# A change to a kernel

A Trainium2 kernel in raw Bass for eight cores. Each change is traced through the code before it is run; then its result is given, and at the end why.

## The inputs

From the reference program:

~~~python
kernel_name = 'mk_conv_attn_hybrid_d2_conv_nchw96_83e6d9'
~~~

The reference program's inputs, by name, type and shape, before any split over the cores:

~~~text
x: float32 [8, 96, 56, 56]
L0_conv_w_qkv: float32 [288, 96]
L0_conv_b_qkv: float32 [288]
L0_conv_w_dm: float32 [49, 64, 7, 7]
L0_conv_b_dm: float32 [49]
L0_conv_bias_table: float32 [49, 3]
L0_conv_w_proj: float32 [96, 96]
L0_conv_b_proj: float32 [96]
L1_attn_Wqkv: float32 [96, 288]
L1_attn_bqkv: float32 [288]
L1_attn_Wff: float32 [96, 96]
L1_attn_bff: float32 [96]
L1_ffn_W1: float32 [384, 96]
L1_ffn_b1: float32 [384]
L1_ffn_W2: float32 [96, 384]
L1_ffn_b2: float32 [96]
~~~

## The kernel

This version passes the check below. Parts that the changes do not touch are left out, as marked.

~~~python
import concourse.bass as bass
from concourse import mybir
from contextlib import ExitStack
F32, F32R, BF16 = mybir.dt.float32, mybir.dt.float32r, mybir.dt.bfloat16
F16, F8 = mybir.dt.float16, mybir.dt.float8e5
ALU = mybir.AluOpType
ACT = mybir.ActivationFunctionType
AX = mybir.AxisListType
CORES = 8
C, H, W = 96, 56, 56
N = H * W
NH, HD, WIN = 3, 32, 7
NO = WIN * WIN
PAD = WIN // 2
HP, WP = H + 2 * PAD, W + 2 * PAD
CA = C + 1
ROWS2 = H // 2
ROWP = HP // 2
NP = 7
TILES = 15
PN = ROWP * TILES
XN = HP * TILES
MN = ROWS2 * (W // 4)
YT = 4
ZERO, HALF, TWO, MTWO, ONE, MONE, INF = range(NP)
GROUPS = (2, 2, 2, 2, 2, 2, 1)
GSCALE = (-1.0 / 2, 32.0 / 45, 1.0 / 36, -1.0 / 60, -1.0 / 3, 1.0 / 9, 1.0)
XF_OPS = 12
XF_READY = (3, 2, 5, 6, 9, 10, 12)
XF_FREE = (2, 4, 6, 7)
COMB_READY = {HALF: 5, TWO: 10, MTWO: 12, ONE: 17, MONE: 19}
RAW = ((0, 8), (8, 16), (16, 24), (24, 31))
KH = 2 * HD
WSLOTS = 8
KDVE = (MTWO, MONE, INF)
KACT = (ZERO, HALF, TWO, ONE)
LAST_EV = 8
LAST_LG = 3
T = 4
TAPS_OF = {"P": (0, 4), "Q": (4, 3), "R": (7, 4)}
XT = 11
QK_ROWS = ((0, 9), (9, 8))
T = 4
QW = T + WIN - 1
NQ = QW * QW
NB1 = W // T
NB = NB1 * NB1
HB = NB // 2
UNITS = NH * 4
SEG, LEAD = 131, 30
NCH = 7
CP = N // NCH
CB = NB // NCH
SR = CP // W + 2 * PAD
VR = 6
QUADS = NB // 4
ZG = 4
ZSUB = [(0, 2), (2, 4), (4, 6), (6, 7)]
STRIPS = 5
PT = CP // 4
LH, LD = 6, 16
FF = 3
CHAIN = 4
NW = 16
AV = (("value_sum", 0, 0), ("windows", 0, 2), ("windows", 0, 3), ("project", 1), ("tok_split", 2),
      ("value_sum", 0, 1), ("tok_n", 2), ("residual", 1), ("windows", -1, 0), ("value_sum", 0, 2), ("tok_t", 1),
      ("value_sum", 0, 3), ("windows", -1, 1), ("gram", 2))
ONCE = {0: [("soft_max", UNITS - 2)], 1: [("soft_exp", UNITS - 2)], 2: [("probs", UNITS - 2)],
        3: [("soft_max", UNITS - 1)], 4: [("soft_exp", UNITS - 1), ("strip", 5)], 6: [("probs", UNITS - 1)],
        8: [("strip", 6)]}
SLOT = (("ln2_n", 1), ("attn", 0), ("hidden", 2, 0), ("ln2", 0), ("q_bf16", 1), ("hidden", 2, 1),
        ("hidden", 2, 2), ("ffn_out", 3), ("xq", 1), ("ffn_bias", 3))
def group_of_quad(q):
    return q // 7 * ZG + (q % 7) // 2
def order():
    out = [("single", ZERO), ("w", ZERO)] + [("raw", 0, n) for n in range(4)] + [("comb", HALF), ("xf", 0, 0), ("qk", 0, 0)]
    out += [("w", HALF), ("qk", 0, 1)]
    early = {(0, 0): [("comb", TWO), ("xf", 0, 1)], (0, 1): [("comb", MTWO)], (0, 2): [("comb", ONE)],
             (0, 3): [("comb", MONE)], (0, 5): [("xf", 1, 0)], (0, 6): [("xf", 1, 1)],
             (1, 5): [("xf", 2, 1)]}
    late = {(0, 1): [("xf", 0, 2)], (0, 2): [("xf", 0, 3), ("bias",), ("single", INF)], (0, 3): [("raw", 1, 0), ("raw", 1, 1)],
            (0, 4): [("raw", 1, 2), ("raw", 1, 3)], (0, 6): [("xf", 1, 2)], (1, 0): [("xf", 1, 3)],
            (1, 2): [("raw", 2, 0), ("raw", 2, 1)], (1, 3): [("raw", 2, 2), ("raw", 2, 3)], (1, 4): [("xf", 2, 0)],
            (1, 6): [("xf", 2, 2)], (2, 0): [("xf", 2, 3)], (2, 4): [("strip", 0), ("strip", 1)]}
    prep = 0
    for h in range(NH):
        for k in range(NP):
            out.append(("conv", h, k, 0))
            out += early.get((h, k), [])
            if h or k:
                out.append(("evac", h - (k == 0), (k - 1) % NP))
            if h and k < 4:
                out.append(("soft_max", 4 * h - 4 + k))
            if GROUPS[k] == 2:
                out.append(("conv", h, k, 1))
            ahead = NP * h + k + 2
            if h == 0 and k + 2 < NP:
                out.append(("w", k + 2))
            if ahead < NP * NH:
                out.append(("qk", *divmod(ahead, NP)))
            out += late.get((h, k), [])
            if h and k < 4:
                out.append(("soft_exp", 4 * h - 4 + k))
            if h and 1 <= k < 5:
                out.append(("probs", 4 * h - 5 + k))
            if h == 1 and k == 0:
                out.append(("quantise",))
            elif h and prep < 11:
                out.append(("prep", prep))
                prep += 1
            if h == NH - 1 and k == 6:
                out.append(("windows", 0))
    out += [("evac", NH - 1, INF)]
    out += [("strip", t) for t in range(2, 5)]
    g = UNITS - 4
    out += [("soft_max", g), ("soft_max", g + 1), ("windows", 1), ("soft_exp", g), ("probs", g), ("windows", 2), ("windows", 3),
            ("soft_exp", g + 1), ("probs", g + 1)]
    for k in range(NCH + 2):
        for what, behind, *m in AV:
            t = k - behind
            if 0 <= t < NCH:
                if what == "windows":
                    out += [("windows", t * 7 + q) for q in range(*ZSUB[m[0]]) if t * 7 + q >= 4]
                elif what == "value_sum":
                    out += [("value_sum", t * ZG + m[0])] + ONCE.get(t * ZG + m[0], [])
                else:
                    out.append((what, t, *m))
    out.append(("gram_sum",))
    out += [("chain", c) for c in range(CHAIN)]
    for k in range(NCH + 3):
        for what, behind, *m in SLOT:
            if what == "attn":
                out += [("attn", t) for t in (range(2) if k == 0 else (k + 1,)) if t < NCH]
            elif 0 <= k - behind < NCH:
                out.append((what, k - behind, *m))
    return out
ORDER = order()
def build(nc, x_d, w_qkv, b_qkv, w_dm, b_dm, table, w_proj, b_proj, wqkv1, bqkv1, wff, bff,
          w1, b1, w2, b2, out_d):
    ctx = ExitStack()
    with ctx:
        def sb(name, shape, dt=F32):
            return ctx.enter_context(nc.sbuf_tensor(name, shape, dt))
        x_img = x_d.rearrange("b c h w -> (b c) (h w)")
        out_img = out_d.rearrange("b c h w -> (b c) (h w)")
        PS = [ctx.enter_context(nc.psum_tensor(f"bank{b}", [128, 512], F32)) for b in range(8)]
        conv_ps = (PS[0], PS[1])
        raw_ps = (PS[2], PS[5])
        wt_ps = (PS[3], PS[4])
        pt_ps = PS[4]
        prep_ps = PS[7]
        win_ps, z_ps = (PS[2], PS[1], PS[0]), PS[6:8]
        proj_ps, tok1_ps, gram_ps = PS[5], PS[3], PS[4]
        tok_t_ps = PS[5]
        token_ps, attn_ps = (PS[3], PS[0]), (PS[6], PS[7])
        hid_ps, y_ps = (PS[5], PS[4], PS[1]), PS[2]
        ident = sb("ident", [128, 128])
        identb = sb("identb", [128, 128], BF16)
        x1 = sb("x1", [C, N])
        xp = sb("xp", [CA, HP * WP])
        ws = sb("ws", [128, 1576])
        lg = sb("lg", [2 * NO, T, MN])
        ev = sb("ev", [2 * NO, 7, MN])
        ex = sb("ex", [HB, 2, 8, NO])
        exw = sb("exw", [HB, 4, T * (SEG + 1)])
        ah = sb("ah", [128, NB, NH * T * T], F16)
        al = sb("al", [128, NB, NH * T * T], F16)
        gst = sb("gst", [C, NCH, 6]); gmv = sb("gmv", [C, 2]); gdv = sb("gdv", [C, 4])
        tst = sb("tst", [PT, 2, 4, 6]); tmv = sb("tmv", [PT, 2, 4, 2]); trs = sb("trs", [PT, 2, 4])
        mx = sb("mx", [HB, 2, 8]); sm = sb("sm", [HB, 2, 8]); rs = sb("rs", [HB, 8])
        mhalf = sb("mhalf", [128, 4])
        wqk = sb("wqk", [CA, NH, 2 * HD])
        wv = sb("wv", [C, CA])
        wpt = sb("wpt", [C, C])
        ph = sb("ph", [CA, NH, C])
        bo = sb("bo", [2 * NO, NH]); bdm = sb("bdm", [2 * NO, 1])
        bp = sb("bp", [C, 1])
        gmat = sb("gmat", [C, C])
        wa = sb("wa", [CA, 3 * C])
        wqt = sb("wqt", [C, CA])
        wf = sb("wf", [C, C])
        bfr = sb("bfr", [CA, C])
        mask = sb("mask", [C, C])
        m_m = sb("m_m", [CA, C])
        w1t = sb("w1t", [C, FF * 128], BF16)
        w2t = sb("w2t", [128, FF, C], BF16)
        b1q = sb("b1q", [128, FF]); b2q = sb("b2q", [C, 1])
        with ExitStack() as conv_ctx:
            dx = conv_ctx.enter_context(nc.sbuf_tensor("dx", [128, 6, PN], F32))
            gx = conv_ctx.enter_context(nc.sbuf_tensor("gx", [128, 4, PN], F32))
            rx = conv_ctx.enter_context(nc.sbuf_tensor("rx", [128, 2, PN], F32))
            pl = conv_ctx.enter_context(nc.sbuf_tensor("pl", [128, NP, PN], F32))
            qkh, qkl = (conv_ctx.enter_context(nc.sbuf_tensor(n, [128, NP, PN], F32R)) for n in ("qkh", "qkl"))
            wch, wcl = (conv_ctx.enter_context(nc.sbuf_tensor(n, [128, 2 * NP - 1, YT * 2 * NO], F32R))
                        for n in ("wch", "wcl"))
        vh = sb("vh", [NQ, VR, 4, 128], F16)
        vl = sb("vl", [NQ, VR, 4, 128], F16)
        strips = [sb(f"strip{t}", [CA, NB1 * SR * QW]) for t in range(STRIPS)]
        assert 2 * VR * 4 * 128 * 2 + 2 * NB1 * SR * QW * 4 <= (6 + 4 + 2 + NP) * PN * 4
        z_sb = sb("z_sb", [CA, 2, CB * NH * T * T])
        zx = sb("zx", [128, N])
        xo = sb("xo", [C, 2, CP])
        tok = sb("tok", [PT, 2, 4, CA])
        thl = sb("thl", [PT, 2, 4, 2, 128], F16)
        q8 = sb("q8", [PT, 4, C], F8)
        qb = sb("qb", [PT, 4, C], BF16)
        h16 = sb("h16", [128, 2, CP], F16)
# ... lines 208 to 232 left out
        names = """
         x_in0 x_in1 w_dm_in w_qk_in w_in const_ok dm_pad_ok wqk_pe wqk_ok wt_pe wch_ok wcl_ok one_ok comb_ok
         quant_ok quant_ok2 prep_pe prep_ok bias_ok
         gst_ok gn_st gn_mm gn_mean gn_var gn_var2 geps_ok gn_rs xn_ok xb_ok raw_mm raw_ok xf_ok
         qk_hi qk_lo conv_ok ev_act ev_free ev_ok lg_ok
# ... lines 238 to 243 left out
        S = {n: ctx.enter_context(nc.semaphore(n)) for n in names.split()}
        (x_in0, x_in1, w_dm_in, w_qk_in, w_in, const_ok, dm_pad_ok, wqk_pe, wqk_ok, wt_pe, wch_ok, wcl_ok, one_ok, comb_ok,
         quant_ok, quant_ok2, prep_pe, prep_ok, bias_ok,
         gst_ok, gn_st, gn_mm, gn_mean, gn_var, gn_var2, geps_ok, gn_rs, xn_ok, xb_ok, raw_mm, raw_ok, xf_ok,
         qk_hi, qk_lo, conv_ok, ev_act, ev_free, ev_ok, lg_ok,
# ... lines 249 to 256 left out
        N_CONST_GN, N_CONST_QK, N_CONST, N_WIN, N_ALL = 3, 9, 15, 17, 20
        xp_v = xp[:, :].rearrange("p (r c) -> p r c", c=WP)
        x1_rows = x1[:, :].rearrange("p (r c) -> p r c", c=W)
        XN_ROWS = ((0, 32), (32, H))
        def product(h, k):
            return NP * h + k
        def raw_bank(n):
            return raw_ps[n % 2]
        def conv_bank(gg):
            return conv_ps[gg % 2][0:2 * NO, 0:MN]
        def weight(k, grp):
            return 2 * k + grp
        def tap(x):
            return s_raw.rearrange("p (c y x) -> p y c x", y=WIN, x=WIN)[:, :, :, x]
        def mix(n):
            return s_mix[0:NO, n, :, :]
        def combined(k, grp):
            return s_w[0:NO, weight(k, grp) % WSLOTS, KH:KH * (WIN + 1)].rearrange("p (y c) -> p y c", c=KH)
        def wt_bank(k, grp):
            return wt_ps[weight(k, grp) % 2][:, 0:YT * 2 * NO]
        def diagonal(slot, vy):
            flat = exw[:, slot * 2 + vy, 0:T * (SEG + 1)]
            return flat.rearrange("p (x s) -> p x s", s=SEG + 1)[:, :, LEAD:LEAD + WIN * QW]\
                .rearrange("p x (i j) -> p x i j", j=QW)[:, :, :, 0:WIN]
        def unit(g):
            return g // 2 % 2, g // 4, g % 2
        def lt_bank(g):
            return PS[6] if g % 2 and g < UNITS - 2 else PS[3]
        def lg_v(g, x):
            half, h, a = unit(g)
            return lg[:, x, (2 * a + half) * HB:(2 * a + half + 1) * HB]
        def probs_v(t, g, vy):
            half, h, a = unit(g)
            n0 = h * T * T + (2 * a + vy) * T
            return t[0:NQ, half * HB:(half + 1) * HB, n0:n0 + T]
        def probs_bank(g, vy):
            return lt_bank(g) if vy else pt_ps
        def probs_ps(g, vy):
            return probs_bank(g, vy)[0:NQ, 0:T * HB].rearrange("p (b x) -> p b x", x=T)
        def win_v(q):
            return win_ps[q % 3][0:NQ, 0:4 * CA].rearrange("p (b c) -> p b c", c=CA)
        def strip_wait(e, t):
            e.wait_ge(strip_ok, t + 1)
        def run(stages):
            for what, *a in ORDER:
                if what in stages:
                    stages[what](*a)
        block = ctx.enter_context(nc.Block())
        @block.sync
        def _(e):
# ... lines 307 to 309 left out
            for dst, src in (
                    (s_qkv, w_qkv.rearrange("(m o) c -> o m c", m=3)),
                    (wqk[C:CA, :, 0:HD], b_qkv[0:C].rearrange("(a h o) -> a h o", a=1, h=NH)),
                    (wqk[C:CA, :, HD:2 * HD], b_qkv[C:2 * C].rearrange("(a h o) -> a h o", a=1, h=NH))):
                e.dma_start(dst, src, allow_slow_non_contiguous=True).then_inc(w_qk_in, 16)
            e.dma_start(s_raw, w_dm.rearrange("o c y x -> o (c y x)")).then_inc(w_dm_in, 16)
            for dst, src in (
# ... lines 317 to 325 left out
                    (wf[:, :], wff), (bfr[C:CA, :], bff.rearrange("(a o) -> a o", a=1))):
                e.dma_start(dst, src, allow_slow_non_contiguous=True).then_inc(w_in, 16)
            def ffn_out(t):
                e.wait_ge(o_ok, t + 1)
                e.dma_start(out_img[:, t * CP:(t + 1) * CP], xo[:, t % 2, :]).then_inc(out_ok[t % 2], 16)
            run({"ffn_out": ffn_out})
            for k in range(2):
                e.wait_ge(out_ok[k], 16 * ((NCH + 1 - k) // 2))
        @block.gpsimd
        def _(e):
            made = [0]
            def const(ins):
                ins.then_inc(const_ok, 1)
                made[0] += 1
                e.wait_ge(const_ok, made[0])
            def blocks(m, side):
                mv = m[:, :].rearrange("p (g r) -> p g r", r=side)
                const(e.affine_select(out=mv, in_=mv, compare_op=ALU.is_ge, fill=0.0, base=0,
                                      pattern=[[-side, C // side], [0, side]], channel_multiplier=1))
                const(e.affine_select(out=mv, in_=mv, compare_op=ALU.is_ge, fill=0.0, base=side - 1,
                                      pattern=[[side, C // side], [0, side]], channel_multiplier=-1))
            const(e.memset(gmat[:, :], 1.0 / 3))
            blocks(gmat, 3)
            assert made[0] == N_CONST_GN
            const(e.memset(ident[:, :], 0.0))
            const(e.affine_select(out=ident[:, :], in_=ident[:, :], compare_op=ALU.not_equal, fill=1.0, base=0,
                                  pattern=[[-1, 128]], channel_multiplier=1))
            const(e.memset(mhalf[:, :], -0.5))
            e.memset(xp[:, 0:PAD * WP + PAD], 0.0)
            e.memset(xp[:, (HP - PAD) * WP - PAD:HP * WP], 0.0)
            const(e.memset(bass.AP(xp, PAD * WP + PAD + W, [[HP * WP, CA], [WP, H - 1], [1, 2 * PAD]]), 0.0))
            const(e.memset(xp_v[C:CA, PAD:PAD + H, PAD:PAD + W], 1.0))
            const(e.memset(bass.AP(pl, INF * PN + TILES - 1, [[NP * PN, 128], [TILES, ROWP]]), 0.0))
            assert made[0] == N_CONST_QK
            e.wait_ge(gn_var2, 1)
            e.tensor_scalar(gdv[:, 3:4], gdv[:, 3:4], 1e-5, None, ALU.add).then_inc(geps_ok, 1)
            e.wait_ge(geps_ok, 1)
            e.tensor_tensor(gdv[:, 3:4], gdv[:, 3:4], mhalf[0:C, 0:1], ALU.pow).then_inc(gn_rs, 1)
            const(e.memset(exw[:, :, :], 0.0))
            const(e.tensor_copy(identb[:, :], ident[:, :]))
            const(e.memset(mask[:, :], float(LD) ** -0.5))
            blocks(mask, LD)
            const(e.memset(bfr[0:C, :], 0.0))
            assert made[0] == N_CONST
            def strip_part(t):
                if t == 0:
                    e.wait_ge(qk_lo, NP * NH)
                    const(e.memset(vh[:, :, :, CA:128], 0.0))
                    const(e.memset(vl[:, :, :, CA:128], 0.0))
                    assert made[0] == N_WIN
                elif 1 < t < STRIPS:
                    e.wait_ge(conv_ok, NP * NH)
                elif t >= STRIPS:
                    e.wait_ge(win_ok, 7 * (t - STRIPS + 1))
                src = bass.AP(xp, 2 * T * t * WP, [[HP * WP, CA], [T, NB1], [WP, SR], [1, QW]])
                dst = strip_buf[t % STRIPS].rearrange("p (b y x) -> p b y x", y=SR, x=QW)
                e.tensor_copy(dst, src).then_inc(strip_ok, 1)
                if t == 2:
                    const(e.memset(tok[:, :, :, C:CA], 1.0))
                    const(e.memset(thl[:, 0, :, :, CA:128], 0.0))
                    const(e.memset(thl[:, 1, :, :, CA:128], 0.0))
                    assert made[0] == N_ALL
            def rstd(n):
                e.wait_ge(mv_ok, n + 1)
                e.tensor_scalar(trs[:, n % 2, :], tmv[:, n % 2, :, 1], 1e-5, None, ALU.add).then_inc(eps_ok, 1)
                e.wait_ge(eps_ok, n + 1)
                e.tensor_tensor(trs[:, n % 2, :], trs[:, n % 2, :], mhalf[0:PT, :], ALU.pow).then_inc(trs_ok, 1)
            def tok_split(t):
                e.wait_ge(th_ok, t + 1)
                e.tensor_tensor(thl[:, t % 2, :, 1, 0:CA], tok[:, t % 2, :, :],
                                thl[:, t % 2, :, 0, 0:CA], ALU.subtract).then_inc(tl_ok, 1)
            def ffn_out(t):
                e.wait_ge(y16b_ok, t + 1)
                if t >= 2:
                    e.wait_ge(out_ok[t % 2], 16 * (t // 2))
                e.tensor_tensor(xo[:, t % 2, :], x1[:, t * CP:(t + 1) * CP], y16, ALU.add).then_inc(o_ok, 1)
            run({"strip": strip_part, "tok_t": rstd, "tok_split": tok_split,
                 "ln2": lambda t: rstd(NCH + t), "ffn_out": ffn_out})
        @block.tensor
        def _(e):
            e.wait_ge(const_ok, N_CONST_GN)
            e.wait_ge(gn_st, 1)
            e.matmul(raw_ps[1][0:C, 0:1], gmat[:, :], gmv[:, 0:1], start=True, stop=True).then_inc(gn_mm, 1)
            e.wait_ge(gn_var, 1)
            e.matmul(raw_ps[1][0:C, 0:1], gmat[:, :], gdv[:, 2:3], start=True, stop=True).then_inc(gn_mm, 1)
            e.wait_ge(const_ok, N_CONST_QK)
            e.wait_ge(w_qk_in, 16 * 3)
            for m in range(2):
                e.transpose(PS[6 + m][0:C, 0:C], s_qkv[:, m, :], ident[0:C, 0:C]).then_inc(wqk_pe, 1)
            def weights(k):
                if k in (ZERO, INF):
                    e.wait_ge(one_ok, 1 if k == ZERO else 2)
                    e.wait_ge(dm_pad_ok, 1)
                else:
                    e.wait_ge(comb_ok, COMB_READY[k])
                for grp in range(GROUPS[k]):
                    n = weight(k, grp)
                    if n >= 2:
                        e.wait_ge(wcl_ok, n - 1)
                    for yy in range(2 * YT):
                        last = e.transpose(wt_bank(k, grp)[:, yy * NO:(yy + 1) * NO],
                                           s_w[0:NO, n % WSLOTS, yy * KH:yy * KH + 2 * KH], ident[0:NO, 0:NO])
                    last.then_inc(wt_pe, 1)
            def raw(h, n):
                g = 4 * h + n
                if h == 0:
                    e.wait_ge(wqk_ok, 3)
                    e.wait_ge(gn_var2, 1)
                    e.wait_ge(xn_ok, 1 if n < 2 else 2)
                if g >= 2:
                    e.wait_ge(raw_ok, g - 1)
                r0, r1 = RAW[n]
                for f in range(2):
                    last = e.matmul(raw_bank(g)[64 * f:64 * f + 64, 0:(r1 - r0) * WP], wqk[:, h, :],
                                    xp_v[:, 2 * r0 + f:2 * r1:2, :], start=True, stop=True)
                last.then_inc(raw_mm, 1)
            def conv(h, k, part):
                gg = product(h, k)
                if part == 0:
                    if h == 0:
                        e.wait_ge(wcl_ok, weight(k, GROUPS[k] - 1) + 1)
                    e.wait_ge(qk_lo, gg + 1)
                    if k >= 2:
                        if k - 2 in KACT:
                            e.wait_ge(ev_act, len(KACT) * h + KACT.index(k - 2) + 1)
                        else:
                            e.wait_ge(ev_free, len(KDVE) * h + KDVE.index(k - 2) + 1)
                    elif h:
                        e.wait_ge(ev_free, len(KDVE) * (h - 1) + KDVE.index(k + NP - 2) + 1)
                for y in range(YT):
                    for term, (wt, src) in enumerate(((wch, qkh), (wch, qkl), (wcl, qkh))):
                        rhs = bass.AP(src, k * PN + y * TILES + part, [[NP * PN, 128], [TILES, 2], [2 * TILES, NB1], [1, NB1]])
                        last = e.matmul(conv_bank(gg), wt[:, weight(k, part), y * 2 * NO:(y + 1) * 2 * NO], rhs,
                                        start=(part == 0 and y == 0 and term == 0),
                                        stop=(part == GROUPS[k] - 1 and y == YT - 1 and term == 2))
                if part == GROUPS[k] - 1:
                    last.then_inc(conv_ok, 1)
            def prep(n):
                b = prep_ps
                if n == 0:
                    e.wait_ge(w_in, 16 * NW)
                    e.wait_ge(const_ok, N_CONST)
                else:
                    e.wait_ge(prep_ok, n)
                if n == 0:
                    ins = e.transpose(b[0:C, 0:C], s_proj, ident[0:C, 0:C])
                elif n == 1:
                    ins = e.transpose(b[0:C, 0:CA], wa[:, 0:C], ident[0:CA, 0:CA])
                elif n < 2 + FF:
                    e.wait_ge(quant_ok2, 1)
                    ins = e.transpose(b[0:C, 0:64].bitcast(BF16), s_w1b[:, n - 2, :], identb[:, :])
                elif n < 2 + 2 * FF:
                    m = n - 2 - FF
                    ins = e.transpose(b[:, 0:C // 2].bitcast(BF16), s_w2b[:, m * 128:(m + 1) * 128],
                                      identb[0:C, 0:C])
                else:
                    h = n - 2 - 2 * FF
                    ins = e.matmul(b[0:CA, 0:C], wv[h * HD:(h + 1) * HD, :], wpt[h * HD:(h + 1) * HD, :],
                                   start=True, stop=True)
                ins.then_inc(prep_pe, 1)
            def soft_max(g):
                e.wait_ge(lg_ok, LAST_LG * (g // 4 + 1))
                e.wait_ge(ev_free, len(KDVE) * (g // 4 + 1))
                if g == UNITS - 1:
                    e.wait_ge(al_ok, 2 * g)
                elif g >= 2:
                    e.wait_ge(al_ok, 2 * g - 2)
                for x in range(T):
                    last = e.transpose(lt_bank(g)[0:HB, x * 2 * NO:(x + 1) * 2 * NO], lg_v(g, x),
                                       ident[0:2 * NO, 0:2 * NO])
                last.then_inc(lt_ok, 1)
            def probs(g):
                e.wait_ge(exw_ok, g + 1)
                if g:
                    e.wait_ge(al_ok, 2 * g - 1)
                for vy in range(2):
                    o0 = LEAD - QW * (2 * (g % 2) + vy)
                    for px in range(T):
                        o = px * SEG + o0
                        last = e.transpose(probs_bank(g, vy)[0:NQ, px:T * (HB - 1) + px + 1:T],
                                           exw[:, g % 2 * 2 + vy, o:o + NQ], ident[0:HB, 0:HB])
                    last.then_inc(pt_ok, 1)
            def windows(q):
                t = q // 7
                if q % 7 == 0:
                    strip_wait(e, t)
                if q == 0:
                    e.wait_ge(raw_ok, 4 * NH)
                elif q == 1:
                    e.wait_ge(ev_free, len(KDVE) * NH - 1)
                elif q == 2:
                    e.wait_ge(ev_free, len(KDVE) * NH)
                else:
                    e.wait_ge(vl_ok, q - 2)
                for b in range(4):
                    by, bx = (4 * q + b) // NB1 - 2 * t, (4 * q + b) % NB1
                    o = (bx * SR + T * by) * QW
                    last = e.transpose(win_ps[q % 3][0:NQ, b * CA:(b + 1) * CA],
                                       strip_buf[t % STRIPS][:, o:o + NQ], ident[0:CA, 0:CA])
                last.then_inc(win_ok, 1)
            def value_sum(zg):
                t, sub = divmod(zg, ZG)
                q0, q1 = 7 * t + ZSUB[sub][0], 7 * t + ZSUB[sub][1]
                e.wait_ge(vl_ok, q1)
                e.wait_ge(al_ok, 2 * UNITS if 4 * q1 > HB else 2 * UNITS - 4)
                if zg >= 2:
                    e.wait_ge(z_ok, zg - 1)
                else:
                    e.wait_ge(prep_ok, 11)
                for q in range(q0, q1):
                    for b in range(4):
                        blk = 4 * q + b
                        o = (blk - 4 * q0) * NH * T * T
                        for n, (a, v) in enumerate(((ah, vh), (al, vh), (ah, vl))):
                            last = e.matmul(z_ps[zg % 2][:, o:o + NH * T * T], v[:, q % VR, b, :],
                                            a[0:NQ, blk, :], start=(n == 0), stop=(n == 2))
                last.then_inc(z_mm, 1)
            def project(t):
                e.wait_ge(z_ok, ZG * (t + 1))
                e.wait_ge(raw_ok, 4 * NH)
                e.wait_ge(xt_t, max(t - 1, 0))
                zv = z_sb[:, t % 2, :].rearrange("p (b n) -> p b n", b=CB)
                for h in range(NH):
                    last = e.matmul(proj_ps[0:C, 0:CP], ph[:, h, :], zv[:, :, h * T * T:(h + 1) * T * T],
                                    start=(h == 0), stop=(h == NH - 1))
                last.then_inc(proj_ok, 1)
            def to_tokens(bank, t):
                for k in range(4):
                    last = e.transpose(bank[0:PT, k * C:(k + 1) * C],
                                       x1[:, t * CP + k * PT:t * CP + (k + 1) * PT], ident[0:C, 0:C])
                return last
            def tok_transpose(t):
                e.wait_ge(x1_ok, t + 1)
                e.wait_ge(tok_ok, t)
                e.wait_ge(al_ok, 2 * UNITS)
                to_tokens(tok1_ps, t).then_inc(tok_t, 1)
            def gram(t):
                e.wait_ge(x1_ok, min(t + 2, NCH))
                e.wait_ge(xt_t, t)
                e.wait_ge(tok_ok, t + 1)
                for k in range(4):
                    e.transpose(tok_t_ps[0:CA, k * PT:(k + 1) * PT], tok[:, t % 2, k, :], ident[0:PT, 0:PT])
                e.wait_ge(tl_ok, t + 1)
                for k in range(4):
                    for n, (a, b) in enumerate(((0, 0), (0, 1), (1, 0))):
                        last = e.matmul(gram_ps[:, 0:CA], thl[:, t % 2, k, a, :], thl[:, t % 2, k, b, 0:CA],
                                        start=(t == 0 and k == 0 and n == 0),
                                        stop=(t == NCH - 1 and k == 3 and n == 2))
                last.then_inc(gram_ok, 1)
            def chain(c):
                if c == 0:
                    e.wait_ge(gs_ok, 1)
                    e.wait_ge(xt_t, NCH)
                else:
                    e.wait_ge(chain_ok, c)
                lhs, rhs, m = ((gs, wa[:, 2 * C:3 * C], CA), (t_m, wa[:, C:2 * C], C),
                               (kv, wf[:, :], C), (wqt[:, :], r_m, CA))[c]
                e.matmul(hid_ps[0][0:m, 0:C], lhs, rhs, start=True, stop=True).then_inc(chain_mm, 1)
            def attn(t):
                e.wait_ge(chain_ok, CHAIN)
                e.wait_ge(t1_ok, max(t - 1, 0))
                e.matmul(attn_ps[t % 2][0:C, 0:CP], m_m[:, :], zx[0:CA, t * CP:(t + 1) * CP],
                         start=True, stop=True).then_inc(attn_mm, 1)
            def ln2(t):
                e.wait_ge(t1_ok, t + 1)
                e.wait_ge(xq_ok, max(t - 1, 0))
                to_tokens(token_ps[t % 2], t).then_inc(t1_t, 1)
            def xq_part(t):
                e.wait_ge(qb_ok, t + 1)
                for k in range(4):
                    last = e.transpose(token_ps[t % 2][0:C, k * PT // 2:(k + 1) * PT // 2].bitcast(BF16),
                                       qb[:, k, :], identb[0:PT, 0:PT])
                last.then_inc(xq_t, 1)
            def hidden(t, part):
                if part == 0:
                    e.wait_ge(xq_ok, t + 1)
                    for m in range(FF):
                        if t:
                            e.wait_ge(h16_ok, FF * (t - 1) + m + 1)
                        e.matmul(hid_ps[m][:, 0:CP], w1t[:, m * 128:(m + 1) * 128], xq[t % 2], start=True, stop=True)\
                         .then_inc(hid_mm, 1)
            def ffn_out(t):
                e.wait_ge(h8_ok, FF * (t + 1))
                e.wait_ge(y16_ok, t)
                for m in range(FF):
                    last = e.matmul(y_ps[0:C, 0:CP], w2t[:, m, :], h8[:, t % 2, m, :],
                                    start=(m == 0), stop=(m == FF - 1))
                last.then_inc(y_mm, 1)
            run({"w": weights, "raw": raw, "conv": conv, "prep": prep, "soft_max": soft_max, "probs": probs, "windows": windows,
                 "value_sum": value_sum, "project": project, "tok_t": tok_transpose, "gram": gram, "chain": chain,
                 "attn": attn, "ln2": ln2, "xq": xq_part, "hidden": hidden, "ffn_out": ffn_out})
        @block.scalar
        def _(e):
            def copy(out, in_):
                return e.activation(out, in_, ACT.Copy)
            def scaled(out, in_, by):
                return e.activation(out, in_, ACT.Copy, scale=by)
            def single(k):
                if k == ZERO:
                    e.wait_ge(w_dm_in, 16)
                    copy(combined(ZERO, 0), tap(0))
                    copy(combined(ZERO, 1), tap(4)).then_inc(one_ok, 1)
                else:
                    e.wait_ge(wt_pe, weight(INF, 0) - WSLOTS + 1)
                    copy(combined(INF, 0), tap(3)).then_inc(one_ok, 1)
            def weights_high(k):
                for grp in range(GROUPS[k]):
                    e.wait_ge(wt_pe, weight(k, grp) + 1)
                    scaled(wch[:, weight(k, grp), :], wt_bank(k, grp), GSCALE[k]).then_inc(wch_ok, 1)
            def raw(h, n):
                g = 4 * h + n
                e.wait_ge(raw_mm, g + 1)
                if h and n == 0:
                    e.wait_ge(xf_ok, XF_OPS * h)
                r0, r1 = RAW[n]
                src = bass.AP(raw_bank(g), 0, [[512, 128], [1, 6], [WP, r1 - r0], [T, TILES]])
                copy(dx[:, :, r0 * TILES:r1 * TILES].rearrange("p s (r n) -> p s r n", n=TILES), src)\
                    .then_inc(raw_ok, 1)
            def qk(h, k):
                gg = product(h, k)
                e.wait_ge(xf_ok, XF_OPS * h + XF_READY[k])
                if h:
                    e.wait_ge(conv_ok, gg - NP + 1)
                copy(qkh[:, k, :], pl[:, k, :]).then_inc(qk_hi, 1)
            def evac(h, k):
                if k in KACT:
                    e.wait_ge(conv_ok, product(h, k) + 1)
                    e.wait_ge(ev_ok, LAST_EV * h)
                    if k == ONE:
                        e.wait_ge(ev_free, len(KDVE) * h + 1)
                    slot = {ZERO: 0, HALF: 1, TWO: 2, ONE: 2}[k]
                    copy(ev[:, slot, :], conv_bank(product(h, k))).then_inc(ev_act, 1)
            def quantise():
                e.wait_ge(w_in, 16 * NW)
                e.wait_ge(xn_ok, len(XN_ROWS))
                e.activation(x1[:, :], x1[:, :], ACT.Identity, bias=bp[:, 0:1]).then_inc(xb_ok, 1)
            def soft_max(g):
                e.wait_ge(sub_ok, g + 1)
                e.activation(ex[:, g % 2, :, :], ex[:, g % 2, :, :], ACT.Exp).then_inc(ex_ok, 1)
            def probs(g):
                if g == 0:
                    e.wait_ge(wcl_ok, 2 * NP - 1)
                for vy in range(2):
                    e.wait_ge(pt_ok, 2 * g + vy + 1)
                    copy(probs_v(ah, g, vy), probs_ps(g, vy)).then_inc(ah_ok, 1)
            def windows(q):
                e.wait_ge(win_ok, q + 1)
                if q == 0:
                    e.wait_ge(const_ok, N_WIN)
                if q >= VR:
                    e.wait_ge(z_mm, group_of_quad(q - VR) + 1)
                copy(vh[:, q % VR, :, 0:CA], win_v(q)).then_inc(vh_ok, 1)
            def value_sum(zg):
                t, sub = divmod(zg, ZG)
                e.wait_ge(z_mm, zg + 1)
                if sub == 0 and t >= 2:
                    e.wait_ge(proj_ok, t - 1)
                n0, n1 = (4 * NH * T * T * b for b in ZSUB[sub])
                copy(z_sb[:, t % 2, n0:n1], z_ps[zg % 2][0:CA, 0:n1 - n0]).then_inc(z_ok, 1)
            def tok_split(t):
                e.wait_ge(tok_ok, t + 1)
                if t >= 2:
                    e.wait_ge(gram_ok, t - 1)
                else:
                    e.wait_ge(const_ok, N_ALL)
                copy(thl[:, t % 2, :, 0, 0:CA], tok[:, t % 2, :, :]).then_inc(th_ok, 1)
            def gram(t):
                e.wait_ge(gram_ok, t + 1)
                copy(zx[0:CA, t * CP:(t + 1) * CP], tok_t_ps[0:CA, 0:CP]).then_inc(xt_t, 1)
            def q_bf16(t):
                e.wait_ge(q8_ok, t + 1)
                e.wait_ge(xq_t, t)
                copy(qb[:, :, :], q8[:, :, :]).then_inc(qb_ok, 1)
            def xq_part(t):
                e.wait_ge(xq_t, t + 1)
                if t >= 2:
                    e.wait_ge(hid_mm, FF * (t - 1))
                copy(xq[t % 2], token_ps[t % 2][0:C, 0:CP // 2].bitcast(BF16)).then_inc(xq_ok, 1)
            def hidden(t, m):
                f = FF * t + m
                e.wait_ge(hid_mm, f + 1)
                e.wait_ge(h8_ok, max(f - 1, 0))
                h = h16[:, f % 2, :]
                copy(h, hid_ps[m][:, 0:CP]).then_inc(h16_ok, 1)
                if m < FF - 1:
                    e.wait_ge(h16_ok, f + 1)
                    e.activation(h, h, ACT.Relu, bias=b1q[:, m:m + 1]).then_inc(h16b_ok, 1)
            def ffn_out(t):
                e.wait_ge(y_mm, t + 1)
                e.wait_ge(o_ok, t)
                copy(y16, y_ps[0:C, 0:CP]).then_inc(y16_ok, 1)
            run({"single": single, "w": weights_high, "raw": raw, "qk": qk, "evac": evac, "quantise": quantise, "soft_max": soft_max, "probs": probs,
                 "windows": windows, "value_sum": value_sum, "tok_split": tok_split, "gram": gram, "q_bf16": q_bf16,
                 "xq": xq_part, "hidden": hidden, "ffn_out": ffn_out})
        @block.vector
        def _(e):
# ... lines 722 to 741 left out
            e.wait_ge(wqk_pe, 1)
            e.tensor_scalar(wqk[0:C, :, 0:HD], PS[6][0:C, 0:C].rearrange("p (h o) -> p h o", h=NH), scale,
                            None, ALU.mult).then_inc(wqk_ok, 1)
            e.wait_ge(wqk_pe, 2)
            e.tensor_copy(wqk[0:C, :, HD:2 * HD], PS[7][0:C, 0:C].rearrange("p (h o) -> p h o", h=NH))\
             .then_inc(wqk_ok, 1)
            e.wait_ge(gn_rs, 1)
# ... lines 749 to 752 left out
            def mixed(out, a, by, b):
                if mixes[0]:
                    e.wait_ge(comb_ok, mixes[0])
                mixes[0] += 1
                e.scalar_tensor_tensor(out, a, by, b, ALU.mult, ALU.add).then_inc(comb_ok, 1)
            def combine(k):
                if weight(k, 1) >= WSLOTS:
                    e.wait_ge(wt_pe, weight(k, 1) - WSLOTS + 1)
                if k == HALF:
                    e.wait_ge(w_dm_in, 16)
                    a, b = combined(k, 0), combined(k, 1)
# ... lines 764 to 777 left out
                elif k == ONE:
# ... lines 779 to 782 left out
                    mixed(combined(k, 1), tap(5), 1.0, mix(2))
                else:
                    mixed(combined(k, 0), mix(1), -1.0, mix(0))
                    mixed(combined(k, 1), tap(5), -1.0, mix(2))
                assert mixes[0] == COMB_READY[k]
            def weights_low(k):
                for grp in range(GROUPS[k]):
                    n = weight(k, grp)
                    e.wait_ge(wch_ok, n + 1)
                    e.scalar_tensor_tensor(wcl[:, n, :], wt_bank(k, grp), GSCALE[k], wch[:, n, :].bitcast(F32),
                                           ALU.mult, ALU.subtract).then_inc(wcl_ok, 1)
            steps = [0]
            def stepped(out, a, by, b):
                if steps[0]:
                    e.wait_ge(xf_ok, steps[0])
                steps[0] += 1
                e.scalar_tensor_tensor(out, a, by, b, ALU.mult, ALU.add).then_inc(xf_ok, 1)
            def flat(t, a, b):
                return t[:, a:b, :].rearrange("p s n -> p (s n)")
            def transform(h, step):
                if h:
                    e.wait_ge(qk_lo, NP * (h - 1) + XF_FREE[step])
                if step == 0:
                    e.wait_ge(raw_ok, 4 * h + 4)
                    stepped(flat(gx, 0, 4), flat(dx, 0, 4), -1.0, flat(dx, 2, 6))
                    stepped(flat(pl, ZERO, HALF + 1), flat(gx, 0, 2), -4.0, flat(gx, 2, 4))
                    stepped(pl[:, ZERO, :], pl[:, ZERO, :], -0.5, pl[:, HALF, :])
                elif step == 1:
                    stepped(flat(rx, 0, 2), flat(gx, 1, 3), -0.5, flat(gx, 2, 4))
                    stepped(pl[:, TWO, :], rx[:, 0, :], 2.0, rx[:, 1, :])
                    stepped(pl[:, MTWO, :], rx[:, 0, :], -2.0, rx[:, 1, :])
                elif step == 2:
# ... lines 815 to 817 left out
                    stepped(pl[:, MONE, :], rx[:, 0, :], -1.0, rx[:, 1, :])
                else:
                    g0, g2 = (gx[:, n, :].rearrange("p (r n) -> p r n", n=TILES) for n in (0, 2))
                    w1, w2 = (pl[:, n, :].rearrange("p (r n) -> p r n", n=TILES)[:, :, 0:TILES - 1]
                              for n in (HALF, INF))
                    stepped(w2, g2[:, :, 0:TILES - 1], -4.0, g0[:, :, 1:TILES])
                    stepped(w2, w1, -0.5, w2)
            def bias():
                e.wait_ge(w_in, 16 * NW)
                e.tensor_scalar(bo[:, :], bo[:, :], bdm[:, 0:1], None, ALU.add).then_inc(bias_ok, 1)
            def quantise():
                e.wait_ge(w_in, 16 * NW)
                e.tensor_copy(s_w1q, s_w1, saturate=False)
                e.tensor_copy(s_w2q, s_w2, saturate=False)
                e.tensor_copy(s_b1q, s_b1, saturate=False)
                e.tensor_copy(s_b2q, s_b2, saturate=False).then_inc(quant_ok, 1)
                e.wait_ge(quant_ok, 1)
                e.tensor_copy(s_w1b, s_w1q)
                e.tensor_copy(b1q[:, :], s_b1q)
                e.tensor_copy(b2q[:, :], s_b2q)
                e.tensor_copy(s_w2b, s_w2q).then_inc(quant_ok2, 1)
            def prep(n):
                e.wait_ge(prep_pe, n + 1)
                b = prep_ps
# ... lines 842 to 847 left out
                elif n < 2 + 2 * FF:
                    ins = e.tensor_copy(w2t[:, n - 2 - FF, :], b[:, 0:C // 2].bitcast(BF16))
                else:
                    ins = e.tensor_copy(ph[:, n - 2 - 2 * FF, :], b[0:CA, 0:C])
                ins.then_inc(prep_ok, 1)
            def qk(h, k):
                e.wait_ge(qk_hi, product(h, k) + 1)
                e.tensor_tensor(qkl[:, k, :], pl[:, k, :], qkh[:, k, :].bitcast(F32), ALU.subtract).then_inc(qk_lo, 1)
            def evac(h, k):
# ... lines 857 to 877 left out
                elif k == MONE:
# ... lines 879 to 889 left out
                    e.scalar_tensor_tensor(d, d, 0.125, e1, ALU.mult, ALU.add).then_inc(ev_ok, 1)
                else:
                    e.wait_ge(ev_ok, n0 + 8)
                    e.tensor_tensor(lg[:, 3, :], d, m, ALU.add).then_inc(ev_free, 1)
            def soft_max(g):
                e.wait_ge(lt_ok, g + 1)
                lt = lt_bank(g)[0:HB, 0:8 * NO].rearrange("p (x o) -> p x o", o=NO)
                e.tensor_reduce(mx[:, g % 2, :], lt, axis=AX.X, op=ALU.max).then_inc(mx_ok, 1)
                e.wait_ge(mx_ok, g + 1)
                e.wait_ge(exw_ok, max(g - 1, 0))
                e.tensor_tensor(ex[:, g % 2, :, :], lt, mx[:, g % 2, :].unsqueeze(2).to_broadcast([HB, 8, NO]),
                                ALU.subtract).then_inc(sub_ok, 1)
            def soft_exp(g):
                e.wait_ge(ex_ok, g + 1)
                e.tensor_reduce(sm[:, g % 2, :], ex[:, g % 2, :, :], axis=AX.X, op=ALU.add).then_inc(sm_ok, 1)
# ... lines 905 to 915 left out
                last.then_inc(exw_ok, 1)
            def probs(g):
                for vy in range(2):
                    e.wait_ge(ah_ok, 2 * g + vy + 1)
                    e.tensor_tensor(probs_v(al, g, vy), probs_ps(g, vy), probs_v(ah, g, vy), ALU.subtract)\
                     .then_inc(al_ok, 1)
            def windows(q):
                e.wait_ge(vh_ok, q + 1)
                e.tensor_tensor(vl[:, q % VR, :, 0:CA], win_v(q), vh[:, q % VR, :, 0:CA], ALU.subtract)\
                 .then_inc(vl_ok, 1)
            def residual(t):
                e.wait_ge(proj_ok, t + 1)
                e.wait_ge(xb_ok, 1)
                for br in range(2):
                    o = t * CP + br * T * W
                    rows = x1[:, o:o + T * W].rearrange("p (y b x) -> p b y x", b=NB1, x=T)
                    pv = proj_ps[0:C, br * T * W:(br + 1) * T * W].rearrange("p (b y x) -> p b y x", b=NB1, x=T)
                    last = e.tensor_tensor(rows, pv, rows, ALU.add)
                last.then_inc(x1_ok, 1)
            def token_stats(n, bank):
                for k in range(4):
                    last = e.bn_stats(tst[:, n % 2, k, :], bank[0:PT, k * C:(k + 1) * C])
                last.then_inc(st_ok, 1)
                e.wait_ge(st_ok, n + 1)
                for k in range(4):
                    last = e.bn_aggr(tmv[:, n % 2, k, :], tst[:, n % 2, k, :])
                last.then_inc(mv_ok, 1)
            def normalise(n, bank, out, done, **kw):
                e.wait_ge(trs_ok, n + 1)
                for k in range(4):
                    last = e.tensor_scalar(out[:, k, 0:C], bank[0:PT, k * C:(k + 1) * C], tmv[:, n % 2, k, 0:1],
                                           trs[:, n % 2, k:k + 1], ALU.subtract, ALU.mult, **kw)
                last.then_inc(done, 1)
            def tok_transpose(t):
                e.wait_ge(tok_t, t + 1)
                token_stats(t, tok1_ps)
            def tok_n(t):
                if t >= 2:
                    e.wait_ge(gram_ok, t - 1)
                    e.wait_ge(tl_ok, t - 1)
                normalise(t, tok1_ps, tok[:, t % 2, :, :], tok_ok)
            def gram_sum():
                e.wait_ge(gram_ok, NCH)
                e.tensor_copy(gs, gram_ps[0:CA, 0:CA]).then_inc(gs_ok, 1)
            def chain(c):
                e.wait_ge(chain_mm, c + 1)
                b = hid_ps[0]
                if c == 0:
                    ins = e.tensor_copy(t_m, b[0:CA, 0:C])
                elif c == 1:
                    ins = e.tensor_tensor(kv, b[0:C, 0:C], mask[:, :], ALU.mult)
                elif c == 2:
                    ins = e.tensor_copy(r_m, b[0:C, 0:C])
                else:
                    ins = e.tensor_tensor(m_m[:, :], b[0:CA, 0:C], bfr[:, :], ALU.add)
                ins.then_inc(chain_ok, 1)
            def attn(t):
                e.wait_ge(attn_mm, t + 1)
                v = x1[:, t * CP:(t + 1) * CP]
                e.tensor_tensor(v, attn_ps[t % 2][0:C, 0:CP], v, ALU.add).then_inc(t1_ok, 1)
            def ln2(t):
                e.wait_ge(t1_t, t + 1)
                token_stats(NCH + t, token_ps[t % 2])
            def ln2_n(t):
                e.wait_ge(qb_ok, t)
                normalise(NCH + t, token_ps[t % 2], q8[:, :, :], q8_ok, saturate=False)
            def hidden(t, m):
# ... lines 983 to 988 left out
                if m < FF - 1:
                    e.wait_ge(h16b_ok, (FF - 1) * t + m + 1)
                else:
                    e.tensor_scalar(h, h, b1q[:, m:m + 1], 0.0, ALU.add, ALU.max).then_inc(h16c_ok, 1)
                    e.wait_ge(h16c_ok, t + 1)
                e.tensor_copy(h8[:, t % 2, m, :], h, saturate=False).then_inc(h8_ok, 1)
            def ffn_bias(t):
                e.wait_ge(y16_ok, t + 1)
                e.tensor_scalar(y16, y16, b2q[:, 0:1], None, ALU.add).then_inc(y16b_ok, 1)
            run({"comb": combine, "w": weights_low, "xf": transform, "bias": bias, "quantise": quantise, "prep": prep, "qk": qk,
                 "evac": evac, "soft_max": soft_max, "soft_exp": soft_exp, "probs": probs, "windows": windows,
                 "residual": residual, "tok_t": tok_transpose, "tok_n": tok_n, "gram_sum": gram_sum, "chain": chain,
                 "attn": attn, "ln2": ln2, "ln2_n": ln2_n, "hidden": hidden, "ffn_bias": ffn_bias})
_INS = ["x", "L0_conv_w_qkv", "L0_conv_b_qkv", "L0_conv_w_dm", "L0_conv_b_dm", "L0_conv_bias_table",
        "L0_conv_w_proj", "L0_conv_b_proj", "L1_attn_Wqkv", "L1_attn_bqkv", "L1_attn_Wff", "L1_attn_bff",
        "L1_ffn_W1", "L1_ffn_b1", "L1_ffn_W2", "L1_ffn_b2"]
def kernel(**inputs):
# ... lines 1006 to 1010 left out
    for name in _INS:
        a = np.ascontiguousarray(inputs[name])
        for core in range(CORES):
            maps[core][f"in_{name}"] = a[core:core + 1] if name == "x" else a
        shape = maps[0][f"in_{name}"].shape
        args.append(nc.dram_tensor(f"in_{name}", shape, mybir.dt.from_np(a.dtype), kind="ExternalInput").ap())
    args.append(nc.dram_tensor("out_0", (1, C, H, W), F32, kind="ExternalOutput").ap())
# ... lines 1018 to 1021 left out
~~~

## The check

Each version is built for the chip and then run in the instruction-level simulator with its race detector on. The run must end, and the outputs must be finite and agree with the reference within bounds. A version can fail by a data race, a semaphore race, a deadlock, NaN or inf, wrong values, a read of memory that it has not written, or a refusal by the build. The simulator fills memory that was never written with NaN and refuses most reads of bytes that still belong to an earlier tile. The race detector takes semaphore waits and drains, with what follows from them, as order. Queue order serves between TensorE's matmuls and transposes, except in the row-tile case below; on another engine it does not order a compute instruction's write after an earlier compute instruction's read, whatever the distance. It also counts as data races, when nothing orders them, two engines on one PSUM bank and 32-partition quadrant, reads included; two matmuls from different row tiles of one tiling mode into one bank and quadrant; and two Pool instructions in which different Q7 cores both read or both write the same 16 partitions, the cores being counted from each operand's start partition. A wait on an engine's compute instruction covers its earlier compute instructions. Most reads of SBUF or PSUM bytes last written under another tensor's name are refused, padding included.

## Change 1, to the kernel above

~~~diff
--- before.py
+++ after.py
@@ -73,7 +73,7 @@
 def group_of_quad(q):
     return q // 7 * ZG + (q % 7) // 2
 def order():
-    out = [("single", ZERO), ("w", ZERO)] + [("raw", 0, n) for n in range(4)] + [("comb", HALF), ("xf", 0, 0), ("qk", 0, 0)]
+    out = [("spin", 0, 8), ("single", ZERO), ("w", ZERO)] + [("raw", 0, n) for n in range(4)] + [("comb", HALF), ("xf", 0, 0), ("qk", 0, 0)]
     out += [("w", HALF), ("qk", 0, 1)]
     early = {(0, 0): [("comb", TWO), ("xf", 0, 1)], (0, 1): [("comb", MTWO)], (0, 2): [("comb", ONE)],
              (0, 3): [("comb", MONE)], (0, 5): [("xf", 1, 0)], (0, 6): [("xf", 1, 1)],
@@ -113,8 +113,8 @@
     out += [("evac", NH - 1, INF)]
     out += [("strip", t) for t in range(2, 5)]
     g = UNITS - 4
-    out += [("soft_max", g), ("soft_max", g + 1), ("windows", 1), ("soft_exp", g), ("probs", g), ("windows", 2), ("windows", 3),
-            ("soft_exp", g + 1), ("probs", g + 1)]
+    out += [("spin", 1, 12), ("soft_max", g), ("soft_max", g + 1), ("windows", 1), ("spin", 1, 12), ("soft_exp", g), ("probs", g), ("windows", 2), ("windows", 3),
+            ("spin", 1, 8), ("soft_exp", g + 1), ("probs", g + 1)]
     for k in range(NCH + 2):
         for what, behind, *m in AV:
             t = k - behind
@@ -426,6 +426,11 @@
                         last = e.transpose(wt_bank(k, grp)[:, yy * NO:(yy + 1) * NO],
                                            s_w[0:NO, n % WSLOTS, yy * KH:yy * KH + 2 * KH], ident[0:NO, 0:NO])
                     last.then_inc(wt_pe, 1)
+            def spin(late, count):
+                if late:
+                    e.wait_ge(prep_ok, 11)
+                for n in range(count):
+                    e.matmul((PS[7] if late else PS[1])[:, 0:128], ident[:, :], ident[:, :], start=True, stop=True)
             def raw(h, n):
                 g = 4 * h + n
                 if h == 0:
@@ -611,7 +616,7 @@
                     last = e.matmul(y_ps[0:C, 0:CP], w2t[:, m, :], h8[:, t % 2, m, :],
                                     start=(m == 0), stop=(m == FF - 1))
                 last.then_inc(y_mm, 1)
-            run({"w": weights, "raw": raw, "conv": conv, "prep": prep, "soft_max": soft_max, "probs": probs, "windows": windows,
+            run({"spin": spin, "w": weights, "raw": raw, "conv": conv, "prep": prep, "soft_max": soft_max, "probs": probs, "windows": windows,
                  "value_sum": value_sum, "project": project, "tok_t": tok_transpose, "gram": gram, "chain": chain,
                  "attn": attn, "ln2": ln2, "xq": xq_part, "hidden": hidden, "ffn_out": ffn_out})
         @block.scalar
~~~

### Trace

1. The diff, hunk by hunk.
 - `order()`, first line: `("spin", 0, 8)` now leads ORDER.
 - `order()`, tail: `("spin", 1, 12)` before `("soft_max", g)`, `("spin", 1, 12)` before `("soft_exp", g)`, `("spin", 1, 8)` before `("soft_exp", g + 1)`; the order of the old entries is kept.
 - Tensor block: new `spin(late, count)`; a late call waits `prep_ok` at 11; each trip is a matmul of `ident` by `ident` into columns 0:128 of PS[7] (late) or PS[1] (early). No increment.
 - Tensor `run`: the key `"spin"` is added. No other engine's table gets it.

2. Dispatch. `run` does `if what in stages: stages[what](*a)`, so the tuple ("spin", 0, 8) calls `spin(0, 8)` on TensorE and is skipped on sync, gpsimd, scalar and vector. Do other entries depend on their index in ORDER? The handlers receive only their own arguments, and `ONCE`, `early` and `late` are keyed by tile or (h, k). The semaphore targets are formed from those arguments or from running counters that `spin` does not touch, so no count shifts.

3. Operand legality. `ident` is `sb("ident", [128, 128])`, F32. The matmul has K = 128, M = 128, moving size 128, output [128, 128] F32 in PSUM at byte 0 of a bank, 512 bytes per partition out of 2 KiB. The group-norm matmul with `gmat` is already a plain fp32 matmul of this form. Using one SBUF tensor as both operands involves only reads. The product of identities is finite.

4. Is `ident` written before the early spin reads it? Gpsimd makes 3 constants for `gmat` (the memset plus two selects), then the `ident` memset is the 4th and its `affine_select` the 5th. `const` increments `const_ok` and waits for it after each. Before `run`, TensorE executes `e.wait_ge(const_ok, N_CONST_QK)` with the value 9. So both writes to `ident` are complete, over all 128 partitions and 128 columns. The printed code writes `ident` nowhere else; later uses, such as the copy to `identb`, are reads.

5. Early spin, bank PS[1]. Before it, TensorE has written `raw_ps[1]`, which is PS[5], and PS[6] and PS[7] for the `wqk` transposes. PS[1] is `conv_ps[1]`, `win_ps[1]` and `hid_ps[2]`; each of those uses comes later. Could another engine touch PS[1] during the eight matmuls? The first reader is `evac(0, HALF)` on ScalarE, product 1, which waits `conv_ok` at 2. That increment rides on the last matmul of conv product 1, behind the spins on TensorE. The Trainium skill's TensorE page states that matmuls start and complete in program order, so the spins are over by then. The vector lines 722 to 741 are left out; the printed group-norm matmuls put their results in PS[5], and nothing printed points them at PS[1].

6. Does residue in PS[1] reach conv product 1? Its first matmul has part 0, y 0, term 0 with `start=True`. It writes 98 partitions, hence all four quadrants, and the start flag clears the written-bits of the bank there. The first matmul covers 2 × 14 × 14 = 392 columns, which is MN = 28 × 14. Columns 0:128 are overwritten, then accumulated. The spins' diagonal of ones does not survive in the region read.

7. Row tiles on PS[1]. Spin has K = 128; conv has K = 128 from partition 0. These occupy the same row tile, so TensorE queue order suffices. The eight spins among themselves are alike. The `weights` transposes that follow have K = 49, but go to PS[3] and PS[4].

8. Late spin, the wait. How many prep calls exist, and are they ahead? h = 1, k = 0 takes `quantise`; k = 1 to 6 gives prep 0 to 5; h = 2, k = 0 to 4 gives prep 6 to 10. That is 11, and VectorE increments `prep_ok` once in each. The final one needs `prep_pe` 11, issued by TensorE at (2, 4). The first late spin stands after all the convs, `evac` and strips. VectorE's prep 10 precedes that point in ORDER and needs nothing that a spin produces. The wait is met without a cycle; the second and third late spins find it already met.

9. Late spin, bank PS[7]. Its prior users are the `wqk` transpose (read by VectorE, `wqk_ok`) and the `prep_ps` traffic. Prep 10's read is the instruction that carries increment 11, and the earlier VectorE reads come before it. So the wait orders the new writes after every VectorE read of PS[7]. Preps 8 to 10 use K = 32 slices at partitions 0, 32 and 64, which are in another tiling mode than K = 128; `prep_ok` 11 implies that those matmuls completed. No row-tile overlap remains.

10. What other engines do while the late spins run. `lt_bank` gives PS[3] for g = 8, 10 and 11, PS[6] for g = 9; `pt_ps` is PS[4]; `win_ps` is PS[2], PS[1], PS[0]; the last `evac` reads banks 0 and 1. None is PS[7], so ScalarE and VectorE reads of those banks share no bank and quadrant with a spin.

11. The next user of PS[7]. `value_sum(1)` uses `z_ps[1]`, and stands after the third spin in ORDER because value sums begin in the AV loop. Its matmuls have K = NQ = 100, so they reach into the last row strip and cannot sit in a smaller row tile than the spins' full-height one. The first term of each block has `start=True`, and all three terms of a block finish before the next block, so a stale written-bit adds nothing. For zg = 1, quads 2 to 3 give 8 blocks of 48 columns, 0:384, and ScalarE reads exactly 0:384. ScalarE waits `z_mm` at 2, on a later TensorE matmul, which covers the uncounted spins. `attn_ps[1]` comes much later with `start=True`.

12. Does a spin break a pair on TensorE? After `soft_max(9)` the sequence on TensorE is windows 1, spin, probs 8 (`soft_exp(8)`, before probs 8, is VectorE only). `lt_ok` is attached to the last transpose inside `soft_max`, and the accumulation groups of conv are closed (`conv_ok` 21 is issued earlier). `gram` accumulates in PS[4] later. No open group lies in PS[1] or PS[7] at any spin.

13. Weighing. No semaphore gains an increment, no wait was removed, and the new writes are never read. The riskiest access is the late write to PS[7] against VectorE's read of prep 10; `e.wait_ge(prep_ok, 11)` closes it. The early write to PS[1] is closed by `e.wait_ge(const_ok, N_CONST_QK)` for its operand and by conv's `start=True` for its residue. The left-out lines are a small remaining doubt. The forecast is that the version passes, with only TensorE time altered.

Verdict before the run: it passes the check (chance of passing: 96 in 100).

### Result

The version passed the check. It also gave the right result on a Trainium2 chip.

## Why change 1 passed

A near version failed with a data race:

~~~text
PsumBankConflict: PSUM bank conflict (core 0): PE WRITE(bank7) and the earlier DVE READ(bank7) both use PSUM bank 7, partitions 0-31, and nothing orders them: the earlier instruction is DVE instruction #226 and engine PE is only synchronized with DVE instructions through #223.
Prior Instruction I-3630 : DVE TensorCopy wait:S[prep_pe]>=11 out=[dt.float32@ph_set+192:[[288, 97], [1, 96]]] in=[dt.float32@bank7_set:[[512, 97], [1, 96]]]  update:S[prep_ok]++1
[cut]
~~~

From that version to this one:

~~~diff
--- before.py
+++ after.py
@@ -428,4 +428,6 @@
                     last.then_inc(wt_pe, 1)
             def spin(late, count):
+                if late:
+                    e.wait_ge(prep_ok, 11)
                 for n in range(count):
                     e.matmul((PS[7] if late else PS[1])[:, 0:128], ident[:, :], ident[:, :], start=True, stop=True)
~~~

The weak place is PS[7], which is also `prep_ps`. VectorE empties it after every prep product, and the late spins write all 128 of its partitions. The last reader is prep 10, whose `ins = e.tensor_copy(ph[:, n - 2 - 2 * FF, :], b[0:CA, 0:C])` carries the 11th `prep_ok`. In this version `e.wait_ge(prep_ok, 11)` runs on TensorE before any late spin, so that read is complete before the write.

The near version lacks exactly those two lines. Its message names the pair: PE WRITE on bank 7 against a DVE TensorCopy that waits `prep_pe` at 11, writes `ph_set` and updates `prep_ok`. That is prep 10. TensorE was synchronized with VectorE only through instruction 223, while the read is 226. The waits TensorE had already made, among them those on `qk_lo`, on evacuations and on earlier preps, did not reach it.

The rule comes from the check and the message: two engines on one PSUM bank and quadrant need an order, reads included. The PSUM page agrees for the chip. In the kernel before the change, `value_sum` supplies the order itself: its first two groups execute `e.wait_ge(prep_ok, 11)` before using banks 6 and 7. The spins put a use of bank 7 ahead of that wait.

The early spins use PS[1] before any printed reader, and conv restarts that bank with `start=True`.

The trace in hindsight. The forecast was right. Step 9 decided it: the wait for 11 orders the spins after the last VectorE read of PS[7], and step 8 recounts correctly as 6 plus 5 preps. Step 10 is false where it says "the last `evac` reads banks 0 and 1": the last product is 20, an even number, so its evacuation reads bank 0 only; bank 7 is unaffected. Step 8 is loose where it puts the first late spin after all the strips: strips 5 and 6 are issued later, through `ONCE`, and nothing in the wait depends on them. Step 2 is inexact on the keys of `ONCE`, which are value-sum group numbers (`t * ZG + m[0]`) and not tiles; the keys still do not depend on positions in ORDER. Step 5 rested partly on left-out vector lines; the run settles that doubt for the simulator, and the chip gave the right result.

To carry over. When matmuls with an unused result are added to a PSUM bank, find each other engine's last access to that bank and check that semaphore waits or drains, with what follows from them, order it before the new matmuls (for example a wait for its increment or for that of a later compute instruction of the same engine), since a later user's wait comes too late.
